# Relational graph layer: normalised gather, scatter sum, gated cell, MLP with residual

A Trainium2 kernel in raw Bass, and a series of changes to it. Each change is traced through the code, then its result is given.

The kernel first sorts 50,000 edges by relation within 4 blocks of 50 pairs of 128-slot tiles, placing edge data by one-hot matmuls accumulated in `bank[b]`. An edge phase over 200 pairs then normalises gathered rows, applies the relation weights as fp16 high and low parts, sums rows with equal destinations and scatters them to `agg`. A node phase over units of 512 rows turns `agg` into gate values and a hidden state, runs a three-layer MLP and adds the input back. Each engine runs its own instruction stream, in which `run_steps` interleaves several pairs or units at different stages. Counting semaphores, compared with the pair, batch or unit number, order the buffer slots between engines and between dependent instructions of one engine.

## The inputs

The reference program's inputs, by name, type and shape:

~~~text
x: float32 [50000, 256]
src: int32 [50000]
dst: int32 [50000]
edge_type_2: int32 [50000]
L0_gnn_W_rel: float32 [2, 256, 256]
L0_gnn_b_rel: float32 [2, 256]
L0_gnn_W_ih: float32 [1024, 256]
L0_gnn_b_ih: float32 [1024]
L0_gnn_b_hh: float32 [1024]
L0_gnn_W1: float32 [128, 256]
L0_gnn_b1: float32 [128]
L0_gnn_W2: float32 [128, 128]
L0_gnn_b2: float32 [128]
L0_gnn_W3: float32 [256, 128]
L0_gnn_b3: float32 [256]
~~~

## The kernel

This version passes the check below. Parts that the changes do not touch are left out, as marked.

~~~python
import concourse.bass as bass
from concourse import mybir
from contextlib import ExitStack
F32 = mybir.dt.float32
F32R = mybir.dt.float32r
F16 = mybir.dt.float16
I32 = mybir.dt.int32
ALU = mybir.AluOpType
ACT = mybir.ActivationFunctionType
P = 128
D = 256
KH = D // P
NODES = 50000
EDGES = 50000
NUM_REL = 2
LN_EPS = 1e-5
BLOCKS = 4
ROWS = 125
COLS = EDGES // BLOCKS // ROWS
PAIR = 2 * P
BLOCK_PAIRS = (ROWS * COLS + 2 * (PAIR - 1)) // PAIR
BLOCK_TILES = 2 * BLOCK_PAIRS
BLOCK_SLOTS = BLOCK_PAIRS * PAIR
PAIRS = BLOCKS * BLOCK_PAIRS
TILES = 2 * PAIRS
NPAY = 2
BATCH = 10
BATCHES = COLS // BATCH
SPARE = 65536.0
FAR = 1.0e6
AGG_ROWS = -(-(NODES + PAIR) // P) * P
AGG_PART = AGG_ROWS // P * D
ZERO_REPS = 48
ZERO_W = AGG_PART // ZERO_REPS
assert ZERO_W * ZERO_REPS == AGG_PART
ZERO_DMAS = 6
UNIT = 512
UT = UNIT // P
UNITS = -(-NODES // UNIT)
CHUNKS = 6
WEIGHT_LOADS = 17
CHUNK_ROWS = [0, 512, 768, 128, 640, 896]
RH = D // 2
class At:
    def __init__(self, j, u, unroll):
        self.j, self.u, self.unroll = j, u, unroll
    def __add__(self, off):
        return At(self.j, self.u + off, self.unroll)
    def __sub__(self, off):
        return At(self.j, self.u - off, self.unroll)
    @property
    def n(self):
        return self.j * self.unroll + self.u
    def slot(self, ring):
        assert self.unroll % ring == 0
        return self.u % ring
    def turn(self, ring):
        return self.j * (self.unroll // ring) + self.u // ring
    def within(self, count):
        return not isinstance(self.j, int) or 0 <= self.n < count
def wait_from(eng, sem, value):
    if not isinstance(value, int) or value > 0:
        eng.wait_ge(sem, value)
def run_steps(eng, first, loop_from, loop_to, last, unroll, step):
    for n in range(first, loop_from):
        step(At(0, n, unroll))
    with eng.Fori(loop_from // unroll, loop_to // unroll) as j:
        for u in range(unroll):
            step(At(j, u, unroll))
    for n in range(loop_to, last):
        step(At(0, n, unroll))
def build(nc, x, src, dst, rel, w_rel, b_rel, w_ih, b_ih, b_hh, w1, b1, w2, b2, w3, b3, out):
    ctx = ExitStack()
    with ctx:
        ctx.enter_context(nc.allow_non_contiguous_dma(reason="bias columns, once"))
        def sb(name, shape, dt=F32):
            return ctx.enter_context(nc.sbuf_tensor(name, shape, dt))
        def sem(name):
            return ctx.enter_context(nc.semaphore(name))
        bank = [ctx.enter_context(nc.psum_tensor(f"bank{i}", [P, 512], F32)) for i in range(8)]
        agg = nc.dram_tensor("agg", (AGG_ROWS, D), F32).ap()
        dst_rows = nc.dram_tensor("dst_rows", (TILES, P), F32).ap()
# ... lines 83 to 94 left out
        REL_W = KH * 2 * D
# ... lines 96 to 110 left out
        xg = sb("xg", [P, 4, 2, D])
        stats = sb("stats", [P, 2, 2, 6])
        mean_var = sb("mean_var", [P, 4, 2, 2])
        std = sb("std", [P, 2, 2])
        rstd = sb("rstd", [P, 2, 2])
# ... lines 116 to 120 left out
        h_lo = sb("h_lo", [P, 2, KH * PAIR], F16)
        m_hi = sb("m_hi", [P, 2, 2 * D], F16)
        m_lo = sb("m_lo", [P, 2, 2 * D], F16)
        same = sb("same", [P, 2, 3, P], F16)
        same_before = sb("same_before", [P, 2, 3, P], F16)
# ... lines 126 to 131 left out
        def tmp(name, shape, dt=F32):
            return prep_ctx.enter_context(nc.sbuf_tensor(name, shape, dt))
# ... lines 134 to 190 left out
        hot_is_ready = sem("hot_is_ready")
        hot_src_ready = sem("hot_src_ready")
        hot_dst_ready = sem("hot_dst_ready")
        hot_used = sem("hot_used")
        block_placed = sem("block_placed")
        pair_rel_ready = sem("pair_rel_ready")
        src_slots_ready = sem("src_slots_ready")
# ... lines 198 to 213 left out
        shift_ready = sem("shift_ready")
        var_ready = sem("var_ready")
        std_ready = sem("std_ready")
        rstd_ready = sem("rstd_ready")
# ... lines 218 to 224 left out
        m_done = sem("m_done")
        m_hi_ready = sem("m_hi_ready")
        m_ready = sem("m_ready")
        same_ready = sem("same_ready")
        same_before_ready = sem("same_before_ready")
        before_ready = sem("before_ready")
        idx_f_ready = sem("idx_f_ready")
        idx_ready = sem("idx_ready")
        sum_done = sem("sum_done")
        summed_ready = sem("summed_ready")
        agg_loaded = [sem(f"agg_loaded{i}") for i in range(2)]
# ... lines 236 to 275 left out
        GROUPS = weight_groups()
        W_BANK = [bank[4 + g % 4] for g in range(len(GROUPS))]
        def part_view(b, lo, hi, k):
            v = b[:, lo:hi]
            return v.rearrange("p (k o) -> p k o", k=k) if k > 1 else v
        def plain(ap):
            return ap.bitcast(F32) if ap.dtype == F32R else ap
        B_T, B_H, B_M, B_G = (bank[0:2], bank[2:4], bank[4:6], bank[6:8])
        N_T, N_C, N_X, N_Y = (bank[0:2], bank[2:5], bank[5], bank[6:8])
        EDGE_RUN = dict(loop_from=8, loop_to=PAIRS - 8, unroll=4)
        NODE_RUN = dict(loop_from=4, loop_to=UNITS - 4, unroll=2)
        def unit_rows(u):
            return min(u * UNIT, NODES - UNIT) if isinstance(u, int) else u * UNIT
        def unit_view(t, u):
            return t[bass.ds(unit_rows(u), UNIT), :].rearrange("(p t) d -> p t d", t=UT)
# ... lines 291 to 312 left out
            def step(at):
                k = at + 6
                if k.within(PAIRS):
                    wait_from(sp, gathered[k.slot(4)], k.turn(4) * 32)
                    sp.dma_start(src_ring[:, k.slot(4), :], src_slot[:, bass.ds(k.n * 2, 2)]).then_inc(src_loaded[k.slot(4)], 16)
                k = at
                if k.within(PAIRS):
                    wait_from(sp, same_ready, k.n - 3)
                    sp.dma_start(dst_ring[:, k.slot(4), :],
                                 dst_rows[bass.ds(k.n * 2, 2), :].rearrange("t p -> (t p)").partition_broadcast(P)
                                 ).then_inc(dst_loaded[k.slot(4)], 16)
# ... lines 324 to 356 left out
            def times_dst(n, q):
                pool.wait_ge(hot_is_ready, n + 1)
                wait_from(pool, hot_used, n - 1)
                nc.gpsimd.tensor_tensor(hot_tile[:, q, :, 1, :], hot_is[:, q, :, :],
                                        pay_f[:, 1, bass.ds(n * BATCH, BATCH)].unsqueeze(2).to_broadcast(
                                            [ROWS, BATCH, BLOCK_TILES]), ALU.mult).then_inc(hot_dst_ready, 1)
# ... lines 363 to 393 left out
            def node_step(at):
                k = at - 1
                if k.within(UNITS):
                    pool.wait_ge(x_loaded[k.slot(2)], 16 * (k.turn(2) + 1))
                    wait_from(pool, y_ready, k.n - 1)
                    nc.gpsimd.tensor_tensor(xb[:, k.slot(2), :, :], x_in[:, k.slot(2), :, :],
                                            b3_all[:, :].unsqueeze(1).to_broadcast([P, UT, D]), ALU.add).then_inc(xb_ready, 1)
            run_steps(pool, 1, last=UNITS + 1, step=node_step, **NODE_RUN)
        @block.scalar
        def _(act):
# ... lines 404 to 417 left out
            def step(at):
# ... lines 419 to 434 left out
                if k.within(PAIRS):
                    act.wait_ge(m_done, k.n + 1)
                    nc.scalar.activation(m_hi[:, k.slot(2), :], B_M[k.slot(2)][:, :], ACT.Relu).then_inc(m_hi_ready, 1)
                k = at + 2
                if k.within(PAIRS):
                    act.wait_ge(var_ready, k.n + 1)
                    nc.scalar.activation(std[:, k.slot(2), :], mean_var[:, k.slot(4), :, 1], ACT.Sqrt,
                                         bias=eps[:, 0:1]).then_inc(std_ready, 1)
                k = at - 3
                if k.within(PAIRS):
                    act.wait_ge(sum_done, k.n + 1)
                    wait_from(act, scattered, (k.n - 1) * 32)
                    nc.scalar.copy(summed[:, k.slot(2), :, :].rearrange("p t d -> p (t d)"),
# ... lines 448 to 456 left out
            def gate(k, c):
                half = c // 3
                to, fn = ((g_i, ACT.Sigmoid), (g_g, ACT.Tanh), (g_o, ACT.Sigmoid))[c % 3]
                act.wait_ge(chunk_done, k.n * CHUNKS + c + 1)
                col = CHUNK_ROWS[c] // P
                nc.scalar.activation(to[:, half, :], N_C[c % 3][:, :], fn,
                                     bias=gate_b[:, col:col + 1]).then_inc(gate_ready, 1)
            def tanh_cell(k, half):
                act.wait_ge(cell_ready, k.n * KH + half + 1)
                nc.scalar.activation(tcell[:, half, :], cell[:, half, :], ACT.Tanh).then_inc(tcell_ready, 1)
# ... lines 467 to 478 left out
                if k.within(UNITS):
                    act.wait_ge(a_turned, k.n + 1)
                    for h in range(KH):
                        nc.scalar.copy(a_hi[:, k.slot(2), h, :], N_T[h][:, :]).then_inc(a_hi_ready, 1)
                if at.within(UNITS):
                    gate(at, 4)
                k = at - 1
                if k.within(UNITS):
                    act.wait_ge(x2_done, k.n + 1)
                    nc.scalar.activation(x2[:, :], N_X[:, :], ACT.Relu, bias=b2_col[:, 0:1]).then_inc(x2_f_ready, 1)
                if at.within(UNITS):
                    gate(at, 5)
                    tanh_cell(at, 1)
            run_steps(act, -1, last=UNITS + 1, step=node_step, **NODE_RUN)
        @block.vector
        def _(dve):
            done = [0]
            def chained(ins):
                done[0] += 1
                ins.then_inc(prep, 1)
                dve.wait_ge(prep, done[0])
            nc.vector.memset(zeros[:, :], 0.0).then_inc(zero_tile, 1)
            dve.wait_ge(consts, 1)
            nc.vector.tensor_scalar(ident[:, :], iotaf[:, :], part_id[:, 0:1], None, ALU.is_equal)
            nc.vector.tensor_scalar(upper[:, :], iotaf[:, :], part_id[:, 0:1], None, ALU.is_gt).then_inc(ident_ready, 1)
            nc.vector.memset(earlier[:, 1, :], 1.0)
            for tile in (0, 2):
                nc.vector.tensor_scalar(earlier[:, tile, :], iotaf[:, :], part_id[:, 0:1], None, ALU.is_lt)
            nc.vector.memset(brel_parts[:, :], 0.0)
            dve.wait_ge(edges_in, 48)
            chained(nc.vector.tensor_copy(rel_f[:, :, :], edge_i[:, 2, :, :]))
            for r in range(NUM_REL):
                last = nc.vector.tensor_scalar(is_rel[:, r, :, :], rel_f[:, :, :], float(r), None, ALU.is_equal)
            chained(last)
            for r in range(NUM_REL):
                for b in range(BLOCKS):
                    last = nc.vector.tensor_tensor_scan(cum[:, r, b, :], is_rel[:, r, b, :], zeros[0:ROWS, 0:COLS], 0.0,
                                                        ALU.add, ALU.add)
            chained(last)
            nc.vector.tensor_copy(row_total[:, :].rearrange("p (r b) -> p r b", r=2), cum[:, :, :, COLS - 1]).then_inc(totals_ready, 1)
            nc.vector.tensor_copy(pay_f[:, 0, :], edge_i[:, 0, :, :].rearrange("p b c -> p (b c)"))
            nc.vector.tensor_scalar(pay_f[:, 1, :], edge_i[:, 1, :, :].rearrange("p b c -> p (b c)"), 1.0, None, ALU.add)
            dve.wait_ge(prefix_ready, 1)
            nc.vector.tensor_copy(prefix[:, :], bank[0][:, 0:4 * BLOCKS]).then_inc(prefix_read, 1)
            dve.wait_ge(prefix_read, 1)
            nc.vector.tensor_tensor(pair_rel[:, :].rearrange("p (b q) -> p b q", b=BLOCKS), pair_start[:, :, :],
                                    prefix[0:1, 2 * BLOCKS:3 * BLOCKS].unsqueeze(2).to_broadcast([1, BLOCKS, BLOCK_PAIRS]),
                                    ALU.is_ge).then_inc(pair_rel_ready, 1)
            for b in range(BLOCKS):
                nc.vector.tensor_scalar(slot_a[:, b, :], cum[:, 0, b, :], prefix[0:ROWS, b:b + 1],
                                        -1.0 - BLOCK_SLOTS, ALU.add, ALU.add)
                last = nc.vector.tensor_scalar(slot_b[:, b, :], cum[:, 1, b, :], prefix[0:ROWS, BLOCKS + b:BLOCKS + b + 1],
                                               -1.0, ALU.add, ALU.mult)
            chained(last)
            nc.vector.tensor_tensor(slot_a[:, :, :], slot_a[:, :, :], is_rel[:, 0, :, :], ALU.mult)
            chained(nc.vector.tensor_tensor(slot_b[:, :, :], slot_b[:, :, :], is_rel[:, 1, :, :], ALU.mult))
            chained(nc.vector.scalar_tensor_tensor(out=slot_i[:, :, :].rearrange("p b c -> p (b c)"),
                                                   in0=slot_a[:, :, :].rearrange("p b c -> p (b c)"),
                                                   scalar=float(BLOCK_SLOTS),
                                                   in1=slot_b[:, :, :].rearrange("p b c -> p (b c)"),
                                                   op0=ALU.add, op1=ALU.add))
            chained(nc.vector.tensor_scalar(tile_i[:, :, :], slot_i[:, :, :], 7, None, ALU.arith_shift_right))
            chained(nc.vector.tensor_copy(tile_f[:, :], tile_i[:, :, :].rearrange("p b c -> p (b c)")))
            chained(nc.vector.tensor_scalar(tile_i[:, :, :], slot_i[:, :, :], P - 1, None, ALU.bitwise_and))
            chained(nc.vector.tensor_copy(lane_f[:, :], tile_i[:, :, :].rearrange("p b c -> p (b c)")))
            for g, (_, targets) in enumerate(GROUPS):
                dve.wait_ge(w_hi, g + 1)
                for lo, hi, to_hi, to_lo, k in targets:
                    last = nc.vector.tensor_tensor(to_lo, part_view(W_BANK[g], lo, hi, k), plain(to_hi), ALU.subtract)
                last.then_inc(w_lo, 1)
            dve.wait_ge(weights_in, 16 * WEIGHT_LOADS)
            nc.vector.tensor_tensor(gate_b[:, :], bih_col[:, :], bhh_col[:, :], ALU.add)
            chained(nc.vector.tensor_copy(brel_hi[:, :], brel_row[:, :]))
            chained(nc.vector.tensor_tensor(brel_parts[0:2, :], brel_row[:, :], brel_hi[:, :], ALU.subtract))
            nc.vector.tensor_copy(brel_parts[0:1, :], brel_hi[0:1, :]).then_inc(bias_ready, 1)
            def wide(ap, width):
                return ap.unsqueeze(2).to_broadcast([ROWS, BATCH, width])
            def is_tile(n, q):
                wait_from(dve, hot_src_ready, n - 1)
                wait_from(dve, hot_dst_ready, n - 1)
                nc.vector.tensor_tensor(hot_is[:, q, :, :],
                                        iotaf[0:ROWS, 0:BLOCK_TILES].unsqueeze(1).to_broadcast([ROWS, BATCH, BLOCK_TILES]),
                                        wide(tile_f[:, bass.ds(n * BATCH, BATCH)], BLOCK_TILES),
                                        ALU.is_equal).then_inc(hot_is_ready, 1)
            def times_src(n, q):
                dve.wait_ge(hot_is_ready, n + 1)
                wait_from(dve, hot_used, n - 1)
                nc.vector.tensor_tensor(hot_tile[:, q, :, 0, :], hot_is[:, q, :, :],
                                        wide(pay_f[:, 0, bass.ds(n * BATCH, BATCH)], BLOCK_TILES), ALU.mult)
                nc.vector.tensor_tensor(hot_lane[:, q, :, :], iotaf[0:ROWS, :].unsqueeze(1).to_broadcast([ROWS, BATCH, P]),
                                        wide(lane_f[:, bass.ds(n * BATCH, BATCH)], P),
                                        ALU.is_equal).then_inc(hot_src_ready, 1)
            is_tile(0, 0)
            for b in range(BLOCKS):
                first = b * BATCHES
                for n in range(first, first + 2):
                    is_tile(n + 1, (n + 1) % 2)
                    times_src(n, n % 2)
                with dve.Fori(first // 2 + 1, first // 2 + BATCHES // 2 - 1) as g:
                    for q in range(2):
                        is_tile(g * 2 + q + 1, (q + 1) % 2)
                        times_src(g * 2 + q, q)
                for n in range(first + BATCHES - 2, first + BATCHES):
                    if n + 1 < BLOCKS * BATCHES:
                        is_tile(n + 1, (n + 1) % 2)
                    times_src(n, n % 2)
                dve.wait_ge(block_placed, b + 1)
                cols = slice(b * BLOCK_TILES, (b + 1) * BLOCK_TILES)
                nc.vector.tensor_copy(src_slot[:, cols], bank[b][:, 0:BLOCK_TILES]).then_inc(src_slots_ready, 1)
                to = bank[b][:, BLOCK_TILES:2 * BLOCK_TILES]
                chained(nc.vector.tensor_scalar(dst_mark[:, b, :], to, 0.0, FAR, ALU.is_equal, ALU.mult))
                nc.vector.scalar_tensor_tensor(out=dst_slot[:, cols], in0=to, scalar=-1.0,
                                               in1=dst_mark[:, b, :], op0=ALU.add, op1=ALU.add).then_inc(dst_slots_ready, 1)
            dve.wait_ge(dst_turned, 1)
            for b in range(BLOCKS):
                last = nc.vector.tensor_copy(dst_row_sb[:, b, :], bank[4][0:BLOCK_TILES, b * P:(b + 1) * P])
            last.then_inc(dst_row_ready, 1)
            dve.wait_ge(dst_slots_ready, BLOCKS)
            def step(at):
                k = at + 2
                if k.within(PAIRS):
                    dve.wait_ge(stats_ready, k.n + 1)
                k = at
                if k.within(PAIRS):
                    dve.wait_ge(s_hi_ready, k.n + 1)
                    nc.vector.scalar_tensor_tensor(out=s_lo[:, k.slot(2), :], in0=B_T[k.slot(2)][:, :], scalar=0.0,
                                                   in1=s_hi[:, k.slot(2), :], op0=ALU.max,
                                                   op1=ALU.subtract).then_inc(s_ready, 1)
                k = at + 2
                if k.within(PAIRS):
                    for t in range(2):
                        last = nc.vector.bn_aggr(mean_var[:, k.slot(4), t, :], stats[:, k.slot(2), t, :])
                    last.then_inc(var_ready, 1)
                k = at - 2
                if k.within(PAIRS):
                    dve.wait_ge(dst_loaded[k.slot(4)], 16 * (k.turn(4) + 1))
                    if not at.within(PAIRS):
                        dve.wait_ge(sum_done, k.n - 1)
                    nc.vector.tensor_scalar(same[:, k.slot(2), 0, :], dst_ring[:, k.slot(4), 0:P],
                                            dst_slot[:, bass.ds(k.n * 2, 1)], None, ALU.is_equal)
                    nc.vector.tensor_scalar(same[:, k.slot(2), 1:3, :].rearrange("p a b -> p (a b)"), dst_ring[:, k.slot(4), :],
                                            dst_slot[:, bass.ds(k.n * 2 + 1, 1)], None, ALU.is_equal).then_inc(same_ready, 1)
                k = at - 3
                if k.within(PAIRS):
                    dve.wait_ge(before_ready, k.n + 1)
                    nc.vector.scalar_tensor_tensor(out=idx_f[:, k.slot(4), :], in0=before[:, k.slot(4), :], scalar=SPARE,
                                                   in1=dst_slot[:, bass.ds(k.n * 2, 2)], op0=ALU.mult,
                                                   op1=ALU.add).then_inc(idx_f_ready, 1)
                k = at - 1
                if k.within(PAIRS):
                    dve.wait_ge(h_hi_ready, k.n + 1)
                    nc.vector.scalar_tensor_tensor(out=h_lo[:, k.slot(2), :], in0=B_H[k.slot(2)][:, :], scalar=0.0,
                                                   in1=h_hi[:, k.slot(2), :], op0=ALU.max,
                                                   op1=ALU.subtract).then_inc(h_ready, 1)
                k = at - 2
                if k.within(PAIRS):
                    dve.wait_ge(same_ready, k.n + 1)
                    nc.vector.tensor_tensor(same_before[:, k.slot(2), :, :].rearrange("p a b -> p (a b)"),
                                            same[:, k.slot(2), :, :].rearrange("p a b -> p (a b)"),
                                            earlier[:, :, :].rearrange("p a b -> p (a b)"),
                                            ALU.mult).then_inc(same_before_ready, 1)
                    dve.wait_ge(m_hi_ready, k.n + 1)
                    nc.vector.scalar_tensor_tensor(out=m_lo[:, k.slot(2), :], in0=B_M[k.slot(2)][:, :], scalar=0.0,
                                                   in1=m_hi[:, k.slot(2), :], op0=ALU.max,
                                                   op1=ALU.subtract).then_inc(m_ready, 1)
                k = at + 2
                if k.within(PAIRS):
                    dve.wait_ge(std_ready, k.n + 1)
                    nc.vector.reciprocal(rstd[:, k.slot(2), :], std[:, k.slot(2), :]).then_inc(rstd_ready, 1)
                k = at + 3
                if k.within(PAIRS):
                    dve.wait_ge(gathered[k.slot(4)], 32 * (k.turn(4) + 1))
                    for t in range(2):
                        last = nc.vector.bn_stats(stats[:, k.slot(2), t, :], xg[:, k.slot(4), t, :])
                    last.then_inc(stats_ready, 1)
                k = at + 2
                if k.within(PAIRS):
                    dve.wait_ge(rstd_ready, k.n + 1)
                    nc.vector.scalar_tensor_tensor(out=shift[:, k.slot(2), :], in0=mean_var[:, k.slot(4), :, 0], scalar=-1.0,
                                                   in1=rstd[:, k.slot(2), :], op0=ALU.mult,
                                                   op1=ALU.mult).then_inc(shift_ready, 1)
                k = at - 3
                if k.within(PAIRS):
                    dve.wait_ge(idx_f_ready, k.n + 1)
                    nc.vector.tensor_tensor(scatter_idx[:, k.slot(4), :], idx_f[:, k.slot(4), :], spare_row[:, :],
                                            ALU.min).then_inc(idx_ready, 1)
            run_steps(dve, -3, last=PAIRS + 3, step=step, **EDGE_RUN)
            def cell_of(k, half):
                dve.wait_ge(gate_ready, k.n * CHUNKS + half * 3 + 2)
                nc.vector.tensor_tensor(cell[:, half, :], g_i[:, half, :], g_g[:, half, :], ALU.mult).then_inc(cell_ready, 1)
            def hidden(k, half):
                dve.wait_ge(tcell_ready, k.n * KH + half + 1)
                nc.vector.tensor_tensor(hn[:, half, :], g_o[:, half, :], tcell[:, half, :], ALU.mult).then_inc(hn_f_ready, 1)
            def hidden_hi(k, half):
                dve.wait_ge(hn_f_ready, k.n * KH + half + 1)
                nc.vector.tensor_copy(hn_hi[:, k.slot(2), half, :], hn[:, half, :]).then_inc(hn_hi_ready, 1)
            def hidden_lo(k, half):
                dve.wait_ge(hn_hi_ready, k.n * KH + half + 1)
                nc.vector.tensor_tensor(hn_lo[:, k.slot(2), half, :], hn[:, half, :], hn_hi[:, k.slot(2), half, :],
                                        ALU.subtract).then_inc(hn_ready, 1)
            def result(k, part):
                rows = slice(part * UT // 2, (part + 1) * UT // 2)
                if part == 0:
                    dve.wait_ge(y_done, k.n + 1)
                    dve.wait_ge(xb_ready, k.n + 1)
                    wait_from(dve, stored[k.slot(2)], 16 * k.turn(2))
                ins = nc.vector.tensor_tensor(y[:, k.slot(2), rows, :].rearrange("p t d -> p (t d)"), N_Y[part][:, :],
                                              xb[:, k.slot(2), rows, :].rearrange("p t d -> p (t d)"), ALU.add)
                if part == 1:
                    ins.then_inc(y_ready, 1)
            def node_step(at):
                if at.within(UNITS):
                    cell_of(at, 0)
                if (at - 2).within(UNITS):
                    result(at - 2, 0)
                if at.within(UNITS):
                    hidden(at, 0)
                if (at - 2).within(UNITS):
                    result(at - 2, 1)
                if at.within(UNITS):
                    hidden_hi(at, 0)
                k = at - 1
                if k.within(UNITS):
                    dve.wait_ge(x1_f_ready, k.n + 1)
                    nc.vector.tensor_copy(x1_hi[:, :], x1[:, :]).then_inc(x1_hi_ready, 1)
                if at.within(UNITS):
                    hidden_lo(at, 0)
                if k.within(UNITS):
                    dve.wait_ge(x1_hi_ready, k.n + 1)
                    nc.vector.tensor_tensor(x1_lo[:, :], x1[:, :], x1_hi[:, :], ALU.subtract).then_inc(x1_ready, 1)
                k = at + 1
                if k.within(UNITS):
                    for h in range(KH):
                        dve.wait_ge(a_hi_ready, k.n * KH + h + 1)
                        last = nc.vector.tensor_tensor(a_lo[:, k.slot(2), h, :], N_T[h][:, :],
                                                       plain(a_hi[:, k.slot(2), h, :]), ALU.subtract)
                    last.then_inc(a_ready, 1)
                if at.within(UNITS):
                    cell_of(at, 1)
                k = at - 1
                if k.within(UNITS):
                    dve.wait_ge(x2_f_ready, k.n + 1)
                    nc.vector.tensor_copy(x2_hi[:, :], x2[:, :]).then_inc(x2_hi_ready, 1)
                if at.within(UNITS):
                    hidden(at, 1)
                if k.within(UNITS):
                    dve.wait_ge(x2_hi_ready, k.n + 1)
                    nc.vector.tensor_tensor(x2_lo[:, :], x2[:, :], x2_hi[:, :], ALU.subtract).then_inc(x2_ready, 1)
                if at.within(UNITS):
                    hidden_hi(at, 1)
                    hidden_lo(at, 1)
            run_steps(dve, -1, last=UNITS + 2, step=node_step, **NODE_RUN)
        @block.tensor
        def _(pe):
            pe.wait_ge(ident_ready, 1)
            pe.wait_ge(totals_ready, 1)
            nc.tensor.matmul(bank[0][:, 0:2 * BLOCKS], upper[0:ROWS, :], row_total[:, :], start=True, stop=True)
            nc.tensor.matmul(bank[0][:, 2 * BLOCKS:4 * BLOCKS], ones[0:ROWS, :], row_total[:, :],
                             start=True, stop=True).then_inc(prefix_ready, 1)
            pe.wait_ge(weights_in, 16 * WEIGHT_LOADS)
            for g, (blocks, _) in enumerate(GROUPS):
                wait_from(pe, w_lo, g - 3)
                for i, w in enumerate(blocks):
                    last = nc.tensor.transpose(W_BANK[g][:, i * P:(i + 1) * P], w, ident[:, :])
                last.then_inc(w_turned, 1)
            def place(n, b, q):
                pe.wait_ge(hot_src_ready, n + 1)
                pe.wait_ge(hot_dst_ready, n + 1)
                for c in range(BATCH):
                    last = nc.tensor.matmul(bank[b][:, 0:NPAY * BLOCK_TILES], hot_lane[:, q, c, :],
                                            hot_tile[:, q, c, :, :].rearrange("p n t -> p (n t)"), start=False, stop=False)
                last.then_inc(hot_used, 1)
            def clear(b, start):
                return nc.tensor.matmul(bank[b][:, 0:NPAY * BLOCK_TILES], zeros[:, 0:P],
                                        zeros[:, 0:NPAY * BLOCK_TILES], start=start, stop=not start)
            pe.wait_ge(zero_tile, 1)
            pe.wait_ge(prefix_read, 1)
            for b in range(BLOCKS):
                clear(b, True)
                with pe.Fori(b * BATCHES // 2, (b + 1) * BATCHES // 2) as g:
                    for q in range(2):
                        place(g * 2 + q, b, q)
                clear(b, False).then_inc(block_placed, 1)
            pe.wait_ge(w_lo, len(GROUPS))
            pe.wait_ge(dst_slots_ready, BLOCKS)
            for b in range(BLOCKS):
                last = nc.tensor.transpose(bank[4][0:BLOCK_TILES, b * P:(b + 1) * P],
                                           dst_slot[:, b * BLOCK_TILES:(b + 1) * BLOCK_TILES], ident[:, :])
            last.then_inc(dst_turned, 1)
            pe.wait_ge(bias_ready, 1)
            pe.wait_ge(pair_rel_ready, 1)
            pe.wait_ge(dst_row_ready, 1)
            def products(parts):
                (a_h, a_l), (b_h, b_l) = parts
                return (a_h, b_h), (a_l, b_h), (a_h, b_l)
            def step(at):
                k = at
                if k.within(PAIRS):
                    pe.wait_ge(normed, k.n + 1)
                    for h in range(KH):
                        for t in range(2):
                            c = h * PAIR + t * P
                            last = nc.tensor.transpose(B_T[k.slot(2)][:, c:c + P],
                                                       xn[:, k.slot(2), t, h * P:(h + 1) * P], ident[:, :])
                    last.then_inc(s_turned, 1)
                k = at - 1
                if k.within(PAIRS):
                    r = pe.value_load(pair_rel[0:1, bass.ds(k.n, 1)], min_val=0, max_val=1)
                    pe.wait_ge(s_ready, k.n + 1)
                    for m in range(KH):
                        ps = B_H[k.slot(2)][:, m * PAIR:(m + 1) * PAIR]
                        nc.tensor.matmul(ps, brel_parts[:, bass.ds(r * D + m * P, P)], ones16[:, :], start=True, stop=False)
                        todo = []
                        for kk in range(KH):
                            w = [relT[:, bass.ds(r * REL_W + (kk * 2 + s) * D + m * P, P)] for s in range(2)]
                            v = [t[:, k.slot(2), kk * PAIR:(kk + 1) * PAIR] for t in (s_hi, s_lo)]
                            todo += products((w, v))
                        for i, (lhs, rhs) in enumerate(todo):
                            last = nc.tensor.matmul(ps, lhs, rhs, start=False, stop=i == len(todo) - 1)
                    last.then_inc(h_done, 1)
                k = at - 2
                if k.within(PAIRS):
                    r = pe.value_load(pair_rel[0:1, bass.ds(k.n, 1)], min_val=0, max_val=1)
                    pe.wait_ge(h_ready, k.n + 1)
                    for t in range(2):
                        ps = B_M[k.slot(2)][:, t * D:(t + 1) * D]
                        nc.tensor.matmul(ps, ones16[:, 0:P], brel_parts[:, bass.ds(r * D, D)], start=True, stop=False)
                        todo = []
                        for kk in range(KH):
                            c = kk * PAIR + t * P
                            w = [relT[:, bass.ds(r * REL_W + (kk * 2 + s) * D, D)] for s in range(2)]
                            v = [u[:, k.slot(2), c:c + P] for u in (h_hi, h_lo)]
                            todo += products((v, w))
                        for i, (lhs, rhs) in enumerate(todo):
                            last = nc.tensor.matmul(ps, lhs, rhs, start=False, stop=i == len(todo) - 1)
                    last.then_inc(m_done, 1)
                k = at - 3
                if k.within(PAIRS):
                    pe.wait_ge(m_ready, k.n + 1)
                    pe.wait_ge(same_ready, k.n + 1)
                    wait_from(pe, summed_ready, k.n - 1)
                    s = k.slot(2)
                    for ps, todo in (
                        (B_G[s][:, 0:D], [(same[:, s, 0, :], m[:, s, 0:D]) for m in (m_hi, m_lo)]
                         + [(same[:, s, 1, :], m[:, s, D:2 * D]) for m in (m_hi, m_lo)]),
                        (B_G[s][:, D:2 * D], [(same[:, s, 2, :], m[:, s, D:2 * D]) for m in (m_hi, m_lo)]),
                    ):
                        for i, (lhs, rhs) in enumerate(todo):
                            last = nc.tensor.matmul(ps, lhs, rhs, start=i == 0, stop=i == len(todo) - 1)
                    last.then_inc(sum_done, 1)
            run_steps(pe, 0, last=PAIRS + 3, step=step, **EDGE_RUN)
            pe.wait_ge(summed_ready, PAIRS)
            def chunk(k, c):
                wait_from(pe, gate_ready, k.n * CHUNKS + c - 2)
                if c == 0:
                    pe.wait_ge(a_ready, k.n + 1)
                todo = []
                for kk in range(KH):
                    w = [ihT[:, kk, s, c * P:(c + 1) * P] for s in range(2)]
                    v = [t[:, k.slot(2), kk, :] for t in (a_hi, a_lo)]
                    todo += products((w, v))
                for i, (lhs, rhs) in enumerate(todo):
                    last = nc.tensor.matmul(N_C[c % 3][:, :], lhs, rhs, start=i == 0, stop=i == len(todo) - 1)
                last.then_inc(chunk_done, 1)
            def turn_agg(k):
                pe.wait_ge(agg_loaded[k.slot(2)], 16 * (k.turn(2) + 1))
                wait_from(pe, a_ready, k.n)
                for h in range(KH):
                    for t in range(UT):
                        last = nc.tensor.transpose(N_T[h][:, t * P:(t + 1) * P],
                                                   agg_in[:, k.slot(2), t, h * P:(h + 1) * P], ident[:, :])
                last.then_inc(a_turned, 1)
            def mlp1(k):
                pe.wait_ge(hn_ready, (k.n + 1) * KH)
                wait_from(pe, x2_f_ready, k.n)
                todo = []
                for kk in range(KH):
                    w = [w1T[:, s, kk * RH:(kk + 1) * RH] for s in range(2)]
                    v = [t[:, k.slot(2), kk, :] for t in (hn_hi, hn_lo)]
                    todo += products((w, v))
                for i, (lhs, rhs) in enumerate(todo):
                    last = nc.tensor.matmul(N_X[:, :], lhs, rhs, start=i == 0, stop=i == len(todo) - 1)
                last.then_inc(x1_done, 1)
            def mlp2(k):
                pe.wait_ge(x1_ready, k.n + 1)
                todo = products(([w2T[:, s, :] for s in range(2)], (x1_hi[:, :], x1_lo[:, :])))
                for i, (lhs, rhs) in enumerate(todo):
                    last = nc.tensor.matmul(N_X[:, :], lhs, rhs, start=i == 0, stop=i == len(todo) - 1)
                last.then_inc(x2_done, 1)
            def mlp3(k):
                pe.wait_ge(x2_ready, k.n + 1)
                wait_from(pe, y_ready, k.n)
                for t in range(UT):
                    v = [u[:, t * P:(t + 1) * P] for u in (x2_hi, x2_lo)]
                    todo = products((v, [w3T[:, s, :] for s in range(2)]))
                    for i, (lhs, rhs) in enumerate(todo):
                        last = nc.tensor.matmul(N_Y[t // 2][:, (t % 2) * D:(t % 2 + 1) * D], lhs, rhs,
                                                start=i == 0, stop=i == len(todo) - 1)
                last.then_inc(y_done, 1)
# ... lines 878 to 900 left out
_INS = ['x', 'src', 'dst', 'edge_type_2', 'L0_gnn_W_rel', 'L0_gnn_b_rel', 'L0_gnn_W_ih', 'L0_gnn_b_ih',
        'L0_gnn_b_hh', 'L0_gnn_W1', 'L0_gnn_b1', 'L0_gnn_W2', 'L0_gnn_b2', 'L0_gnn_W3', 'L0_gnn_b3']
def kernel(**inputs):
# ... lines 904 to 906 left out
    from concourse.bass_utils import run_bass_kernel_spmd as _run
    nc = _bacc.Bacc("TRN2", target_bir_lowering=False, num_devices=1)
    arrays, args = {}, []
    for name in _INS:
        a = _np.ascontiguousarray(inputs[name])
        arrays[f"in_{name}"] = a
        args.append(nc.dram_tensor(f"in_{name}", a.shape, _mybir.dt.from_np(a.dtype), kind="ExternalInput").ap())
    args.append(nc.dram_tensor("out_0", (NODES, D), _mybir.dt.float32, kind="ExternalOutput").ap())
# ... lines 915 to 918 left out
~~~

## The check

Each version is built for the chip and then run in the instruction-level simulator with its race detector on. The run must end, and the outputs must be finite and agree with the reference within bounds. A version can fail by a data race (a PSUM bank conflict among them), a semaphore race, a deadlock, NaN or inf, wrong values, a read of memory that it has not written, or a refusal by the build. The simulator fills memory that was never written with NaN and refuses most reads of bytes that still belong to an earlier tile.

## Change 1, to the kernel above

~~~diff
--- before.py
+++ after.py
@@ -554,7 +554,6 @@
             def wide(ap, width):
                 return ap.unsqueeze(2).to_broadcast([ROWS, BATCH, width])
             def is_tile(n, q):
-                wait_from(dve, hot_src_ready, n - 1)
                 wait_from(dve, hot_dst_ready, n - 1)
                 nc.vector.tensor_tensor(hot_is[:, q, :, :],
                                         iotaf[0:ROWS, 0:BLOCK_TILES].unsqueeze(1).to_broadcast([ROWS, BATCH, BLOCK_TILES]),
~~~

The change removes the wait on `hot_src_ready` at the head of `is_tile`, and leaves the wait on `hot_dst_ready` in place. Two things are to be checked: whether each write of `hot_is[:, q]` comes after `times_src` of two batches earlier has read that slot, and whether it comes after `times_dst` of two batches earlier has read it on the other engine.

In `times_src(n, q)` the multiply into `hot_tile[:, q, :, 0, :]` reads `hot_is[:, q, :, :]`, and the `hot_lane` comparison behind it raises `hot_src_ready`. Batches share a slot by `n % 2`. The vector engine issues `is_tile(0)`, `is_tile(1)`, `times_src(0)`, `is_tile(2)`, so batch 2 writes slot 0 two instructions after batch 0's multiply read it. The deleted line, with `n - 1` equal to 1, tied that write to that read. Nothing in `is_tile` does so now.

`times_dst(n, q)` on GpSimd reads the same slot and raises `hot_dst_ready`. The kept wait therefore puts batch 2's write after `times_dst(0)`, and this place holds. It says nothing of `times_src(0)`: `times_dst(0)` itself waits for `hot_is_ready` of 1, which marks only the end of `is_tile(0)`.

At n = 2 the write of `hot_is` has no semaphore path from the vector engine's own read, which is a data race. On a chip the `hot_lane` instruction, 1,280 elements per partition, runs between the two in a strict FIFO queue, but the detector asks for a semaphore path all the same.

Verdict: it fails with a data race.

Result: the version failed with a data race.

~~~text
RaceCondition: Single-core race (core 0)
WRITE(hot_is) without proper synchronization with prior op READ(hot_is) which is DVE instruction #54, but this WRITE is only synchronized with DVE instructions through #52.
Prior Instruction I-1631 : DVE TensorTensor wait:S[hot_is_ready]>=1 out=[dt.float32@hot_tile_set:[[4000, 125], [200, 10], [1, 100]]] in=[dt.float32@hot_is_set:[[2000, 125], [1, 1000]], dt.float32@pay_f_set:[[800, 125], [1, 10], [0, 100]]] op=AluOpType.mult 
Current Instruction I-1634 : DVE TensorTensor wait:S[hot_dst_ready]>=1 out=[dt.float32@hot_is_set:[[2000, 125], [1, 1000]]] in=[dt.float32@iotaf_set:[[128, 125], [0, 10], [1, 100]], dt.float32@tile_f_set+20:[[400, 125], [1, 10], [0, 100]]] op=AluOpType.is_equal  update:S[hot_is_ready]++1
~~~

## Change 2, to the kernel above

~~~diff
--- before.py
+++ after.py
@@ -598,6 +598,10 @@
                 k = at + 2
                 if k.within(PAIRS):
                     dve.wait_ge(stats_ready, k.n + 1)
+                    nc.vector.engine_nop()
+                    for t in range(2):
+                        last = nc.vector.bn_aggr(mean_var[:, k.slot(4), t, :], stats[:, k.slot(2), t, :])
+                    last.then_inc(var_ready, 1)
                 k = at
                 if k.within(PAIRS):
                     dve.wait_ge(s_hi_ready, k.n + 1)
~~~

The change inserts an `engine_nop` and a `bn_aggr` pass that increments `var_ready` directly after the `stats_ready` wait in `step`. Two things are to be checked: whether every write of a `mean_var` slot is ordered against the `ACT.Sqrt` activation that reads it, and whether the count of `var_ready` matches the pair number that its waiter assumes.

`ACT.Sqrt` reads `mean_var[:, k.slot(4), :, 1]` after `act.wait_ge(var_ready, k.n + 1)`. The inserted pass raises the count to 1 for pair 0, yet the old pass for the same pair still stands below `s_lo` and writes that slot once more. The activation is therefore released with a write of its slot still to come, and nothing orders the two.

Each pair now gives two increments of `var_ready`. After pair 0 the count is 2, which pair 1's activation takes as its own, so the count is wrong as well.

A third conflict comes before both. In step -2 the vector engine waits for `stats_ready` of 1, runs `engine_nop`, then aggregates pair 0 with t = 0 and t = 1. Pair -2 has no `s_lo`, so the old pass follows at once and writes `mean_var[:, 0, 0, :]` a second time. The nop precedes both passes and no wait lies between them, so no semaphore orders the two writes. That write needs no semaphore trip, while the activation needs one, and the surplus increment comes an instruction later. The result is a data race on `mean_var`.

Verdict: it fails with a data race.

Result: the version failed with a data race.

~~~text
RaceCondition: Single-core race (core 0)
WRITE(mean_var) without proper synchronization with prior op WRITE(mean_var) which is DVE instruction #191, but this WRITE is only synchronized with DVE instructions through #189.
Prior Instruction I-1977 : DVE BNStatsAggregate out=[dt.float32@mean_var_set:[[16, 128], [1, 2]]] in=[dt.float32@stats_set:[[24, 128], [1, 6]]] 
Current Instruction I-1979 : DVE BNStatsAggregate out=[dt.float32@mean_var_set:[[16, 128], [1, 2]]] in=[dt.float32@stats_set:[[24, 128], [1, 6]]] 
~~~

## Change 3, to the kernel above

~~~diff
--- before.py
+++ after.py
@@ -598,17 +598,16 @@
                 k = at + 2
                 if k.within(PAIRS):
                     dve.wait_ge(stats_ready, k.n + 1)
+                    nc.vector.engine_nop()
+                    for t in range(2):
+                        last = nc.vector.bn_aggr(mean_var[:, k.slot(4), t, :], stats[:, k.slot(2), t, :])
+                    last.then_inc(var_ready, 1)
                 k = at
                 if k.within(PAIRS):
                     dve.wait_ge(s_hi_ready, k.n + 1)
                     nc.vector.scalar_tensor_tensor(out=s_lo[:, k.slot(2), :], in0=B_T[k.slot(2)][:, :], scalar=0.0,
                                                    in1=s_hi[:, k.slot(2), :], op0=ALU.max,
                                                    op1=ALU.subtract).then_inc(s_ready, 1)
-                k = at + 2
-                if k.within(PAIRS):
-                    for t in range(2):
-                        last = nc.vector.bn_aggr(mean_var[:, k.slot(4), t, :], stats[:, k.slot(2), t, :])
-                    last.then_inc(var_ready, 1)
                 k = at - 2
                 if k.within(PAIRS):
                     dve.wait_ge(dst_loaded[k.slot(4)], 16 * (k.turn(4) + 1))
~~~

The change moves the `bn_aggr` pass and its `var_ready` increment ahead of the `s_lo` computation, directly after the `stats_ready` wait and a new `engine_nop`. Two things are to be checked: whether `bn_aggr` reads `stats` only after `bn_stats` has finished writing that slot, and whether all readers of the `mean_var` slot from four pairs earlier are done before `bn_aggr` writes it.

Call the pair n = `at + 2`. Its two `bn_stats` are issued in step n - 3, and the second raises `stats_ready` to n + 1. `dve.wait_ge(stats_ready, k.n + 1)` stands ahead of `bn_aggr`, with only `engine_nop` between. The Trainium skill's page "PSUM — Partial Sum Buffer" states that VectorE's queue is strict FIFO, so the counted second instruction vouches for the first. `stats` is complete when it is read.

`mean_var` is indexed by `k.slot(4)`, so pair 6, in step 4, overwrites pair 2. Pair 2's `ACT.Sqrt` had ended when the vector engine passed `dve.wait_ge(std_ready, k.n + 1)` with 3 in step 0. Pair 2's `shift` read is a vector instruction of step 0, ahead of pair 6's `bn_stats` in step 3, and the wait for `stats_ready` of 7 covers it. Both reads are over.

The next user of the `stats` slot, pair n + 2 in step n - 1, comes after the `std_ready` wait of n + 1, which follows `var_ready` of n + 1. That count still rises once per pair. The waits keep their order and the increment only comes sooner, so no circle forms.

Verdict: it passes the check.

Result: the version passed the check.
